# A change to a kernel

A Trainium2 kernel in raw Bass. Each change is traced through the code before it is run; then its result is given, and at the end why.

## The inputs

The reference program's inputs, by name, type and shape:

~~~text
x: float32 [16, 128, 256]
ctx_1024: float32 [16, 128, 256]
g_xattn: float32 [2]
g_ffn: float32 [2]
L0_xattn_Wq: float32 [256, 256]
L0_xattn_bq: float32 [256]
L0_xattn_Wk: float32 [256, 256]
L0_xattn_bk: float32 [256]
L0_xattn_Wv: float32 [256, 256]
L0_xattn_bv: float32 [256]
L0_xattn_Wo: float32 [256, 256]
L0_xattn_bo: float32 [256]
L0_ffn_shared_w1: float32 [512, 256]
L0_ffn_shared_w2: float32 [256, 512]
L0_ffn_expert_w1: float32 [8, 512, 256]
L0_ffn_expert_w2: float32 [8, 256, 512]
L0_ffn_router_w: float32 [8, 256]
L0_ffn_ln_gamma: float32 [256]
L0_ffn_ln_beta: float32 [256]
L1_xattn_gamma_media: float32 [256]
L1_xattn_beta_media: float32 [256]
L1_xattn_gamma_lat: float32 [256]
L1_xattn_beta_lat: float32 [256]
L1_xattn_Wq: float32 [256, 1024]
L1_xattn_bq: float32 [1024]
L1_xattn_Wkv: float32 [256, 2048]
L1_xattn_bkv: float32 [2048]
L1_xattn_Wo: float32 [1024, 256]
L1_xattn_bo: float32 [256]
L1_ffn_proj_w: float32 [8, 256]
L1_ffn_proj_b: float32 [8]
L1_ffn_expert_bias: float32 [8]
L1_ffn_fc1_w: float32 [8, 512, 256]
L1_ffn_fc1_b: float32 [8, 512]
L1_ffn_fc2_w: float32 [8, 256, 512]
L1_ffn_fc2_b: float32 [8, 256]
L1_ffn_sh1_w: float32 [1024, 256]
L1_ffn_sh1_b: float32 [1024]
L1_ffn_sh2_w: float32 [256, 1024]
L1_ffn_sh2_b: float32 [256]
~~~

## The kernel

This version passes the check below. Parts that the changes do not touch are left out, as marked.

~~~python
from contextlib import ExitStack
import concourse.bass as bass
from concourse import mybir
F32 = mybir.dt.float32
F32R = mybir.dt.float32r
BF16 = mybir.dt.bfloat16
I32 = mybir.dt.int32
U32 = mybir.dt.uint32
ALU = mybir.AluOpType
ACT = mybir.ActivationFunctionType
AX = mybir.AxisListType
P = 128
LN_EPS = 1e-5
PARTS3 = ((0, 0), (0, 1), (1, 0))
def at_least(eng, sem, value):
# ... lines 16 to 21 stand in the diff
    start = 0
    for n in range(1, len(used) + 1):
        if n == len(used) or used[n] != used[n - 1] + 1:
            pool.sem_clear(range(used[start], used[n - 1] + 1))
            start = n
def most_tiles(blocks, experts):
    return (blocks * P + experts * (P - 1)) // P
class Steps:
    def __init__(self, eng, sem, base=0):
        self.eng, self.sem, self.base, self.n = eng, sem, base, 0
    def step(self, ins):
        ins.then_inc(self.sem, 1)
        self.n += 1
        self.eng.wait_ge(self.sem, self.base + self.n)
def norm_length(twice):
    return 15 + (twice > 0)
def norm_step(dve, n, stats, mean, rstd, tmp, twice):
    a, b, v = tmp
    n = n if twice > 0 or n < 4 else n + 1
    if n == 0:
        dve.tensor_tensor(mean, stats[:, :, 1], stats[:, :, 4], ALU.add)
        dve.tensor_tensor(a, stats[:, :, 1], stats[:, :, 4], ALU.subtract)
        return dve.tensor_tensor(v, stats[:, :, 2], stats[:, :, 5], ALU.add)
    if n == 1:
# ... lines 46 to 67 left out
def program(nc, A, out):
    NB, S, D = A["x"].shape
# ... lines 70 to 72 left out
    def sb(name, shape, dt=F32, where=ctx, side="left"):
        return where.enter_context(nc.sbuf_tensor(name, shape, dt, side=side))
    def ps(name, shape, dt=F32, where=ctx):
        return where.enter_context(nc.psum_tensor(name, shape, dt))
    def sem(name, where=ctx):
        return where.enter_context(nc.semaphore(name))
    with ctx:
# ... lines 80 to 90 left out
        g = dict(nc=nc, A=A, sb=sb, ps=ps, sem=sem, NB=NB, D=D, KD=KD, x_sb=x_sb, ctx_sb=ctx_sb, ident=ident,
# ... lines 92 to 94 left out
        with ExitStack() as over, ExitStack() as ahead, ExitStack() as early:
            NE, F, _ = A["L0_ffn_expert_w1"].shape
            KF = F // P
            m0 = dict(w1t=sb("m0_w1t", [P, NE + 1, KD, F], F32R, early), w2t=sb("m0_w2t", [P, NE + 1, KF, D], F32R, early),
# ... lines 99 to 102 left out
                      xg=nc.dram_tensor("m0_sorted", (most_tiles(NB, NE) * P, D), F32, kind="Internal").ap())
# ... lines 104 to 108 left out
            m = dict(rows=rows, w1=sb("a1_wq", [P, 2, KD * KS * P], F32R), w2=sb("a1_wk", [P, 2, KS * D], F32R),
# ... lines 110 to 112 left out
        feed_forward_1(nc, A, sb, ps, sem, NB, D, KD, x_sb, ident, gates, x_stats, x_mean, x_rstd, nt, m1, m, out)
def attention_0(nc, A, sb, ps, sem, NB, D, KD, x_sb, ctx_sb, ident, gates, x_mean, x_rstd, c_mean, c_rstd,
                x_stats, c_stats, nt, m0, both):
    NH = 16
    HD = D // NH
    NG = 4
    NQK, NV = 3, 4
    NE, F = A["L0_ffn_expert_w1"].shape[:2]
    KF = F // P
    NHALF, NRAW = 2 * (NE + 1), 3
    w1t, w2t, s1, s2, ones, zeros, xg = (m0[n] for n in ("w1t", "w2t", "s1", "s2", "ones", "zeros", "xg"))
    with ExitStack() as c:
        W = {n: sb(f"a0_w{n}", [P, KD, D], F32, c) for n in "qkvo"}
# ... lines 126 to 153 left out
        psS = [ps(f"a0_psS{j}", [P, NG, P], F32, c) for j in range(2)]
        psT = [ps(f"a0_psT{j}", [P, NG, P], F32, c) for j in range(2)]
        psX = ps("a0_psX", [P, 4, P], F32, c)
        psQ = ps("a0_psQ", [P, 2, 2, P], F32, c)
        psO = ps("a0_psO", [P, 2, 2, P], F32, c)
        psV = ps("a0_psV", [P, 2, D], F32, c)
# ... lines 160 to 178 left out
        with nc.Block() as block:
            @block.sync
            def _(sp):
# ... lines 182 to 187 left out
                def load_w(n, key):
                    sp.dma_start(W[n][:], A["L0_xattn_" + key].rearrange("(k p) n -> p k n", p=P)).then_inc(s[f"w_in{n}"], 16)
# ... lines 190 to 259 left out
            def _(act):
# ... lines 261 to 272 left out
                def first_context():
                    act.wait_ge(s["c0_turned"], 1)
                    act.activation(xcT[0][:, 2:4, :], psX[:, 2:4, :], ACT.Copy).then_inc(s["c0_out"], 1)
                def first_rows():
                    act.wait_ge(s["tx_done"], 1)
                    act.activation(xcT[0][:, 0:2, :], psX[:, 0:2, :], ACT.Copy).then_inc(s["txc_done"], 1)
                def front(i):
                    act.wait_ge(s["tx_done"], i + 1)
                    at_least(act, s["qk_done"], i - 1)
                    act.activation(xcT[i % 2][:], psX[:], ACT.Copy).then_inc(s["txc_done"], 1)
                def project(i):
# ... lines 284 to 293 left out
                    if i == 0:
# ... lines 295 to 298 left out
                        queries_out(psT[0][:, 0:2, :]).then_inc(s["qk_out"], 1)
# ... lines 300 to 304 left out
                def maxima(i):
# ... lines 306 to 309 left out
                    for g in range(NG):
                        ins = act.activation(nmT[:, g, :], psX[:, 0, :], ACT.Identity, scale=pick[:, 0, g:g + 1])
                    ins.then_inc(s["nmc_done"], 1)
                def exps(i, ph):
# ... lines 314 to 316 left out
                    for r in (2 * ph, 2 * ph + 1):
                        ins = act.activation(pT[i % 2][:, r, :, :], psT[r % 2][:], ACT.Exp)
# ... lines 319 to 327 left out
                def keep(h):
                    e, w, _ = half(h)
                    act.wait_ge(s["turned"], h + 1)
                    dst = w1t[:, e, :, :].rearrange("p k f -> p (k f)") if w == 0 else w2t[:, e, :, :].rearrange("p k f -> p (k f)")
                    act.activation(dst, psQ[:].rearrange("p a m t -> p (a m t)").bitcast(BF16), ACT.Copy).then_inc(s["kept"], 1)
                def keep_scale(h):
                    e = half(h)[0]
                    act.wait_ge(s["spread"], second(h) + 1)
                    act.activation(s2[:, e, :], psX[:, 2:4, :].rearrange("p a t -> p (a t)"), ACT.Copy).then_inc(s["s2_done"], 1)
# ... lines 337 to 365 left out
            def _(dve):
# ... lines 367 to 401 left out
                def values(i):
# ... lines 403 to 408 left out
                    for par in range(2):
                        ins = dve.tensor_tensor(v2[i % NV][:, :, 3 * HD * par:3 * HD * par + HD],
                                                psV[:, 0, :].rearrange("p (n a d) -> p n a d", a=2, d=HD)[:, :, par, :],
# ... lines 412 to 443 left out
                def residual(i):
                    dve.wait_ge(s["y_done"], i + 1)
                    dve.wait_ge(s["resid_done"], i + 1)
                    dve.scalar_tensor_tensor(out=x_sb[:, i, :], in0=psV[:, 1, :], scalar=gates[:, 0:1],
# ... lines 448 to 552 left out
            def _(pe):
                rows = lambda r: slice(32 * r, 32 * r + 32)
                def turn_in(i):
# ... lines 556 to 562 left out
                    for n, src in enumerate((xn[i % 2], ctx_sb[:, i, :])):
                        for a in range(KD):
                            if n == 0 or i > 0:
                                ins = pe.transpose(psX[:, 2 * n + a, :], src[:, a * P:(a + 1) * P], ident[:])
                    ins.then_inc(s["tx_done"], 1)
                def first_context():
                    pe.wait_ge(s["c_in0"], 16)
                    for a in range(KD):
                        ins = pe.transpose(psX[:, 2 + a, :], ctx_sb[:, 0, a * P:(a + 1) * P], ident[:])
# ... lines 572 to 576 left out
                    for m in range(2):
                        for a in range(KD):
                            ins = pe.matmul(psQ[:, 1, m, :], W["k"][:, a, m * P:(m + 1) * P], xcT[0][:, 2 + a, :], start=(a == 0), stop=(a == KD - 1))
                    ins.then_inc(s["k0_done"], 1)
                def first_queries():
                    pe.wait_ge(s["txc_done"], 1)
                    pe.wait_ge(s["w_inq"], 16)
                    for m in range(2):
                        for a in range(KD):
                            ins = pe.matmul(psT[0][:, m, :], W["q"][:, a, m * P:(m + 1) * P], xcT[0][:, a, :], start=(a == 0), stop=(a == KD - 1))
                    ins.then_inc(s["qk_done"], 1)
                def value(i):
# ... lines 589 to 592 left out
                    for a in range(KD):
                        ins = pe.matmul(psV[:, 0, :], xcT[i % 2][:, 2 + a, :], W["v"][:, a, :], start=(a == 0), stop=(a == KD - 1))
                    ins.then_inc(s["v_done"], 1)
                def project(i):
                    at_least(pe, s["qk_out"], i)
                    at_least(pe, s["kept"], min(i - 1, NHALF))
                    for w, key in enumerate("qk"):
                        for m in range(2):
                            for a in range(KD):
                                ins = pe.matmul(psQ[:, w, m, :], W[key][:, a, m * P:(m + 1) * P], xcT[i % 2][:, 2 * w + a, :],
                                                start=(a == 0), stop=(a == KD - 1))
                    ins.then_inc(s["qk_done"], 1)
                def scores(i, ph, less, less_ph):
# ... lines 606 to 618 left out
                    for m in range(2):
# ... lines 620 to 622 left out
                        for g in (2 * m, 2 * m + 1) if then else ():
                            for r in other:
                                pe.matmul(psT[r % 2][:, g, :], km[lb][rows(r), m, g % 2, :], q[lb][rows(r), m, :],
                                          start=(g == 0), stop=False, skip_group_check=True)
                    if now:
                        ins.then_inc(s["s_done"], 1)
                    for r in other if then else ():
                        ins = pe.matmul(psT[r % 2][:], every[32 * r:32 * r + 2 * NG, :], nmT[32 * r:32 * r + 2 * NG, :, :],
                                        start=False, stop=True, skip_group_check=True)
                    if then:
                        ins.then_inc(s["st_done"], 1)
                def turn_maxima(i):
# ... lines 635 to 638 left out
                    pe.transpose(psX[:, 0, :], nmw[:].rearrange("p a b -> p (a b)").bitcast(F32), ident[:]).then_inc(s["nmt_done"], 1)
                def weigh(i):
# ... lines 641 to 646 left out
                    for par in range(2):
                        for m in range(2):
                            for r in range(NG):
                                n = 8 * m + 2 * r + par
                                pe.matmul(psO[rows(r), 0, m, :], v2[i % NV][:, n // 2, 2 * HD * par:2 * HD * (par + 1)], pT[i % 2][:, r, 2 * m + par, :],
                                          start=(m == 0 and par == 0), stop=(par == 1), skip_group_check=True)
                        for r in range(NG):
                            ins = pe.matmul(psO[rows(r), 1, :, :], ones2[:, par, :], both[:, r, par, :, :],
                                            start=False, stop=(par == 1), skip_group_check=True)
                    ins.then_inc(s["pv_done"], 1)
                def output(i):
# ... lines 658 to 662 left out
                    for a in range(KD):
                        if i == NB - 1:
                            pe.wait_ge(s["o_done"], i + 1 + a)
                        ins = pe.matmul(psV[:, 1, :], oT[i % 2][:, a, :], W["o"][:, a, :], start=(a == 0), stop=(a == KD - 1))
# ... lines 667 to 679 left out
                def spread(h):
# ... lines 681 to 684 left out
                    for n in range(KD):
                        ins = pe.transpose(psX[:, 2 + n, :], mag2[second(h) % 2][:, n:n + 1].to_broadcast([P, P]), ident[:])
# ... lines 687 to 702 left out
                        output(t - 3)
                    if there(t - 2):
                        weigh(t - 2)
                    if due(t) and t > 0:
                        turn_half(t)
                    scores(t + 1, 0, t - 1, 1)
                    if t == 0:
                        turn_half(t)
                def ending():
                    turn_maxima(NB - 2)
                    output(NB - 4)
                    scores(NB - 1, 1, NB - 2, 0)
                    weigh(NB - 3)
                    scores(NB, 0, NB - 2, 1)
                    spread(NB - 1)
                    turn_maxima(NB - 1)
                    turn_half(NB - 1)
                    output(NB - 3)
                    scores(NB, 1, NB - 1, 0)
                    weigh(NB - 2)
                    scores(NB, 1, NB - 1, 1)
                    turn_half(NB)
                    output(NB - 2)
                    weigh(NB - 1)
# ... lines 727 to 732 stand in the diff
                ending()
def prefix_steps(dve, s, src, bufs, n):
    a, b = src, bufs[0]
    shift, turn = 1, 0
    while shift < n:
        dve.tensor_copy(b[:, 0:shift], a[:, 0:shift])
        s.step(dve.tensor_tensor(b[:, shift:n], a[:, shift:n], a[:, 0:n - shift], ALU.add))
        turn += 1
        a, b = b, bufs[turn % 2]
        shift *= 2
    return a
def mixture_0(nc, A, sb, ps, sem, NB, D, KD, x_sb, ctx_sb, ident, gates, x_mean, x_rstd, c_mean, c_rstd,
              x_stats, c_stats, nt, over, ahead, cleared, m0):
    NE = A["L0_ffn_expert_w1"].shape[0]
    F = A["L0_ffn_expert_w1"].shape[1]
    KF = F // P
    NT = most_tiles(NB, NE)
    SH = NE
    w1t, w2t, s1, s2, gamma, beta, router, ones, upper, xg = (
        m0[n] for n in ("w1t", "w2t", "s1", "s2", "gamma", "beta", "router", "ones", "upper", "xg"))
    yg = nc.dram_tensor("m0_expert_out", (NT * P, D), F32, kind="Internal").ap()
    n_sb = sb("m0_n", [P, NB, D], F32, over, "right")
    prob = sb("m0_prob", [P, NB], F32, over, "right")
    pos = sb("m0_pos", [P, NB], U32, over, "right")
    NH = A["L1_xattn_bq"].shape[0] // P
    weights = dict(bq=sb("a1_bq", [P, NH], F32, over, "right"), bk=sb("a1_bk", [P, NH], F32, over, "right"),
                   bv=sb("a1_bv", [P, NH], F32, over, "right"), bo=sb("a1_bo", [P, D], F32, over, "right"),
                   gam=sb("a1_gam", [P, 2, D], F32, over, "right"), bet=sb("a1_bet", [P, 2, D], F32, over, "right"))
    with ExitStack() as c:
        owner = sb("m0_owner", [P, NT], I32, c)
        scattered = [sem(f"m0_scattered{i}") for i in range(2)]
        NIN, EARLY = 4, 3
# ... lines 765 to 771 left out
        front_0(nc, sb, ps, sem, NB, NT, D, KD, KF, NE, x_sb, ident, gates, x_stats, x_mean, x_rstd, nt, NB - 3, n_sb,
                prob, pos, owner, w1t, w2t, s1, s2, gamma, beta, router, ones, upper, xg, scattered, first_tiles, cleared)
        weights.update(o=sb("a1_rawo", [P, A["L1_xattn_Wo"].shape[0] // P, D], F32, over, "right"))
        centred = sb("a1_centred", [P, 2, D], F32, over, "right")
        kv = [sb(f"a1_kv{i}", [P, 2, D], F32, over, "right") for i in range(2)]
        weights.update(q=sb("a1_rawq", [P, KD, A["L1_xattn_Wq"].shape[1]], F32, ahead, "right"),
                       kv=sb("a1_rawkv", [P, KD, A["L1_xattn_Wkv"].shape[1]], F32, ahead, "right"))
        loaded = {n: sem(f"a1w_{n}_in", ahead) for n in ("q", "kv", "o", "small")}
        y = [sb(f"e0_y{i}", [P, D], F32, ahead, "right") for i in range(2)]
        vT = n_sb[:, NIN:NIN + NH, :]
        y_out = [sem(f"e0_out{i}", ahead) for i in range(2)]
        expert_tiles(nc, sb, ps, sem, NB, NT, D, KD, KF, SH, s2, s1, w1t, w2t, gamma, beta, ident, owner,
                     xg, yg, xin, x_in, EARLY, A, weights, loaded, y, y_out, vT, centred, kv, ctx_sb, c_mean, c_rstd)
    return dict(n_sb=n_sb, prob=prob, pos=pos, yg=yg, weights=weights, loaded=loaded, NT=NT, y_out=y_out, vT=vT, centred=centred, kv=kv)
def front_0(nc, sb, ps, sem, NB, NT, D, KD, KF, NE, x_sb, ident, gates, x_stats, x_mean, x_rstd, nt, normed_ahead, n_sb,
            prob, pos, owner, w1t, w2t, s1, s2, gamma, beta, router, ones, upper, xg, scattered, first_tiles, cleared):
    SH, NQ, PAIRS = NE, KF // 2, NB // 2
    SLOTS = 2
    with ExitStack() as c:
# ... lines 791 to 805 left out
        after, nown = sb("r0_after", [P, NT, NE], F32, c), sb("r0_nown", [P, NT], F32, c)
        psN = [ps(f"m0_psN{i}", [P, KD, 2, P], F32, c) for i in range(SLOTS)]
        psH = [[ps(f"s0_psH{i}{q}", [P, 2, 2 * P], F32, c) for q in range(NQ)] for i in range(2)]
        psY = [ps(f"s0_psY{i}", [P, 2, D], F32, c) for i in range(2)]
        psL = psY[0][:, 1, 0:NB * NE].rearrange("p (b e) -> p b e", e=NE)
        psR = psN[0][:].rearrange("p a b t -> p (a b t)")[:, 0:2 * NB * NE].rearrange("p (n b e) -> p n b e", n=2, e=NE)
        names = ("steps row_done turned h_done h_hi h_lo scored logits_out iota_done hot_done ranked shifted_done exp_done placed "
# ... lines 813 to 817 left out
        with nc.Block() as block:
# ... lines 819 to 831 left out
            def _(pe):
                def turn(i):
                    pe.wait_ge(s["row_done"], 2 * i + 2)
                    at_least(pe, s["h_done"], i - SLOTS + 1)
                    for a in range(KD):
                        for b in range(2):
                            ins = pe.transpose(psN[i % SLOTS][:, a, b, :], n_sb[:, 2 * i + b, a * P:(a + 1) * P], ident[:])
# ... lines 839 to 845 left out
                def up(i, b, first=False):
                    for q in range(NQ):
                        if not first:
                            pe.wait_ge(s["silu"], (i - 2) * NQ + q + 1)
                        for j in range(2):
                            t = 2 * q + j
                            for n, (a, part) in enumerate([(a, part) for a in range(KD) for part in range(2)]):
                                ins = pe.matmul(psH[b][q][:, j, :], w1t[:, SH, a, t * P:(t + 1) * P],
                                                hT[part][:, a, bass.ds(i * 2, 2), :].rearrange("p b t -> p (b t)"),
                                                start=(n == 0), stop=(n == 2 * KD - 1))
                        ins.then_inc(s["up"], 1)
                def down(i, b, first=False):
                    pe.wait_ge(s["g_lo"], i * NQ + NQ)
                    for j in range(2):
                        if not first:
                            pe.wait_ge(s["kept"], (i - 1) * 2 + j + 1)
                        for n, (t, part) in enumerate([(t, part) for t in range(KF) for part in range(2)]):
                            ins = pe.matmul(psY[j][:, 0, :], gs[b][part][:, t, j * P:(j + 1) * P], w2t[:, SH, t, :],
                                            start=(n == 0), stop=(n == 2 * KF - 1))
                        ins.then_inc(s["down"], 1)
                turn(0)
                turn(1)
                for i in range(2, PAIRS):
                    score(i - 2)
                    turn(i)
                    if i in (3, 5):
                        b = (i - 3) // 2
                        pe.wait_ge(s["h_lo"], b + 1)
# ... lines 874 to 894 stand in the diff
            def _(act):
                def stage_rows(i):
                    act.wait_ge(s["turned"], i + 1)
                    at_least(act, s["scored"], i - SLOTS + 1)
                    at_least(act, s["h_lo"], i - SLOTS + 1)
                    for a in range(KD):
                        ins = act.activation(h[i % SLOTS][:, a, :, :], psN[i % SLOTS][:, a, :, :], ACT.Identity, bias=beta[:, a:a + 1],
                                             scale=gamma[:, a:a + 1])
                    ins.then_inc(s["h_done"], 1)
                    act.wait_ge(s["h_done"], i + 1)
                    act.activation(hT[0][:, :, pair(i), :], h[i % SLOTS][:], ACT.Copy).then_inc(s["h_hi"], 1)
                def silu(i, b, first=False):
                    for q in range(NQ):
                        act.wait_ge(s["up"], i * NQ + q + 1)
                        if not first:
                            act.wait_ge(s["g_lo"], (i - 2) * NQ + q + 1)
                        for j in range(2):
                            t = 2 * q + j
                            ins = act.activation(g[b][:, t, :], psH[b][q][:, j, :], ACT.Silu, scale=s1[:, SH, t:t + 1])
                        ins.then_inc(s["silu"], 1)
                    for q in range(NQ):
                        own = slice(2 * q, 2 * q + 2)
                        act.wait_ge(s["silu"], i * NQ + q + 1)
                        if not first and q == 0:
                            act.wait_ge(s["down"], (i - 1) * 2)
                        act.activation(gs[b][0][:, own, :], g[b][:, own, :], ACT.Copy).then_inc(s["g_hi"], 1)
                for i in range(PAIRS):
# ... lines 922 to 926 left out
                for i in range(1, PAIRS // 2):
# ... lines 928 to 930 left out
            def _(dve):
# ... lines 932 to 937 left out
                def lower(i):
                    dve.wait_ge(s["h_hi"], i + 1)
                    dve.tensor_tensor(hT[1][:, :, pair(i), :], h[i % SLOTS][:], hT[0][:, :, pair(i), :].bitcast(F32), ALU.subtract)\
                       .then_inc(s["h_lo"], 1)
                def rows_in():
                    steps, ahead = norm_length(1), normed_ahead // 2
                    for i in range(PAIRS):
# ... lines 945 to 950 left out
                    for i in range(PAIRS - SLOTS, PAIRS):
                        lower(i)
                def choose():
                    dve.wait_ge(s["scored"], PAIRS)
# ... lines 955 to 996 left out
                def keep(i):
                    dve.wait_ge(s["added"], i)
                    for j in range(2):
                        dve.wait_ge(s["down"], i * 2 + j + 1)
                        dve.tensor_tensor(y[:, j, :], psY[j][:, 0, :], s2g[:], ALU.mult).then_inc(s["kept"], 1)
# ... lines 1002 to 1011 left out
                dve.tensor_scalar(s2g[:], s2[:, SH, :], gates[:, 2:3], None, ALU.mult).then_inc(s["s2g"], 1)
# ... lines 1013 to 1015 left out
                for j in range(2):
                    dve.tensor_tensor(y[:, j, :], psY[j][:, 0, :], s2g[:], ALU.mult).then_inc(s["kept"], 1)
# ... lines 1018 to 1023 left out
                for i in range(2, PAIRS // 2):
# ... lines 1025 to 1027 left out
                for b in range(2):
                    keep(PAIRS - 2 + b)
def expert_tiles(nc, sb, ps, sem, NB, NT, D, KD, KF, SH, s2, s1, w1t, w2t, gamma, beta, ident, owner,
                 xg, yg, xin, x_in, loaded_before, A, weights, loaded, y, y_out, vT, centred, kv, ctx_sb, c_mean, c_rstd):
    F = KF * P
    with ExitStack() as c:
        NIN = len(xin)
# ... lines 1035 to 1039 left out
        psA = [ps(f"e0_psA{i}", [P, KD, P], F32, c) for i in range(2)]
        psH = [ps(f"e0_psH{i}", [P, F], F32, c) for i in range(2)]
        psT = [ps(f"e0_psT{i}", [P, KF, P], F32, c) for i in range(2)]
        psY = [ps(f"e0_psY{i}", [P, D], F32, c) for i in range(2)]
        names = "turned scaled steps steps2 split up up_out turned2 silu split2 down y_done v_turned v_done centred normed".split()
        s = {n: sem(f"e0_{n}", c) for n in names}
        NV, NI1 = vT.shape[1] // 2, A["L1_xattn_Wq"].shape[1]
# ... lines 1047 to 1058 left out
        with nc.Block() as block:
# ... lines 1060 to 1101 left out
            def _(pe):
# ... lines 1103 to 1109 left out
                def up(j):
                    b = j % 2
                    e = pe.value_load(owner[0:1, j:j + 1], min_val=0, max_val=SH - 1)
                    pe.wait_ge(s["split"], j + 1)
                    at_least(pe, s["up_out"], j - 1)
                    for n, (a, part) in enumerate([(a, part) for a in range(KD) for part in range(2)]):
                        ins = pe.matmul(psH[b][:], hs[b][part][:, a, :], w1t[:, e, a, :], start=(n == 0), stop=(n == 2 * KD - 1))
                    ins.then_inc(s["up"], 1)
                def turn2(j):
# ... lines 1119 to 1121 left out
                    for t in range(KF):
                        ins = pe.transpose(psT[b][:, t, :], u[b][:, t * P:(t + 1) * P], ident[:])
                    ins.then_inc(s["turned2"], 1)
                def down(j):
                    b = j % 2
                    e = pe.value_load(owner[0:1, j:j + 1], min_val=0, max_val=SH - 1)
                    pe.wait_ge(s["split2"], j + 1)
                    at_least(pe, s["y_done"], j - 1)
                    for n, (t, part) in enumerate([(t, part) for t in range(KF) for part in range(2)]):
                        ins = pe.matmul(psY[b][:], gs[b][part][:, t, :], w2t[:, e, t, :], start=(n == 0), stop=(n == 2 * KF - 1))
# ... lines 1132 to 1155 left out
            def _(act):
# ... lines 1157 to 1169 left out
                def silu(j):
                    b = j % 2
                    e = act.value_load(owner[0:1, j:j + 1], min_val=0, max_val=SH - 1)
                    act.wait_ge(s["turned2"], j + 1)
                    at_least(act, s["split2"], j - 1)
                    for t in range(KF):
                        ins = act.activation(g[b][:, t, :], psT[b][:, t, :], ACT.Silu, scale=s1[:, e, t:t + 1])
                    ins.then_inc(s["silu"], 1)
                def values(n):
                    act.wait_ge(s["v_turned"], n + 1)
                    act.activation(vT[:, 2 * n:2 * n + 2, :].rearrange("p h d -> p (h d)"), psH[(NT + n) % 2][:], ACT.Copy)\
# ... lines 1181 to 1193 left out
            def _(dve):
# ... lines 1195 to 1208 left out
                def out(j):
                    b = j % 2
                    e = dve.value_load(owner[0:1, j:j + 1], min_val=0, max_val=SH - 1)
                    dve.wait_ge(s["down"], j + 1)
                    at_least(dve, y_out[b], j // 2 * 16)
                    dve.tensor_tensor(y[b][:], psY[b][:], s2[:, e, :], ALU.mult).then_inc(s["y_done"], 1)
# ... lines 1215 to 1238 left out
def attention_1(nc, A, sb, ps, sem, NB, D, KD, x_sb, ctx_sb, ident, gates, x_mean, x_rstd, c_mean, c_rstd,
# ... lines 1240 to 1242 left out
    NH = NI // DH
    PAIRS = NB // 2
    scale = float(DH) ** -0.5
    with ExitStack() as c:
        wq, wk = ([w[:, n, :].rearrange("p (k n) -> p k n", k=KD) for n in range(2)] for w in (m["w1"], m["w2"]))
        nw = [sb(f"a1_nw{n}", [P, KD, NH, D], F32R, c) for n in ("hi", "lo")]
        bq, bk, bv, bo, gam, bet = (begun["weights"][n] for n in "bq bk bv bo gam bet".split())
        centred, kv, vT = (begun[n] for n in ("centred", "kv", "vT"))
        results, prob, pos, made = (begun[n] for n in ("n_sb", "prob", "pos", "yg"))
        gathered = [sem(f"e0_gathered{i}") for i in range(NB)]
        READY, SOON = 2, 4
        ENTRIES = [(READY, SOON), (SOON, 2 * SOON), (2 * SOON, NB)]
        NT0, y_out = begun["NT"], begun["y_out"]
        def gather(pool, i):
            pool.indirect_dma_start(results[:, i, :], None, made, bass.IndirectOffsetOnAxis(ap=pos[:, i:i + 1], axis=0)).then_inc(gathered[i], 16)
        def combine(dve, i, combined):
            dve.wait_ge(gathered[i], 16)
            dve.scalar_tensor_tensor(out=x_sb[:, i, :], in0=results[:, i, :], scalar=prob[:, i:i + 1],
                                     in1=x_sb[:, i, :], op0=ALU.mult, op1=ALU.add).then_inc(combined, 1)
        def norm(dve, b, n, centre, normed):
            for m_, (src, mean) in enumerate(((ctx_sb, c_mean), (x_sb, x_mean))):
                ins = dve.scalar_tensor_tensor(out=centred[:, m_, :], in0=src[:, b, :], scalar=mean[:, b:b + 1],
                                               in1=gam[:, m_, :], op0=ALU.subtract, op1=ALU.mult)
            ins.then_inc(centre, 1)
            dve.wait_ge(centre, n)
            for m_, rstd in enumerate((c_rstd, x_rstd)):
                ins = dve.scalar_tensor_tensor(out=kv[b % 2][:, m_, :], in0=centred[:, m_, :], scalar=rstd[:, b:b + 1],
                                               in1=bet[:, m_, :], op0=ALU.mult, op1=ALU.add)
            ins.then_inc(normed, 1)
            dve.wait_ge(normed, n)
        with ExitStack() as r:
            rawq, rawkv, rawo = (begun["weights"][n] for n in ("q", "kv", "o"))
# ... lines 1275 to 1280 stand in the diff
            flat = lambda t: t.rearrange("p a n -> p (a n)")
            with nc.Block() as block:
                @block.sync
                def _(sp):
                    sp.wait_ge(small_in, 128)
                @block.tensor
                def _(pe):
                    pe.wait_ge(o_in, NH // 2 * 16)
                    for h in range(NH):
                        at_least(pe, s["n_out"], h - 2)
# ... lines 1291 to 1296 stand in the diff
                    act.activation(wk[0], rawkv[:, :, 0:NI], ACT.Copy).then_inc(s["k_hi"], 1)
                    for h in range(NH):
                        act.wait_ge(s["n_done"], h + 1)
                        act.activation(nw[0][:, :, h, :], psN[h % 3][:], ACT.Copy)
                        act.activation(made_nw[:, :, h, :], psN[h % 3][:], ACT.Copy).then_inc(s["n_out"], 1)
                @block.gpsimd
                def _(pool):
                    for b in range(2):
                        pool.wait_ge(y_out[b], (NT0 + 1 - b) // 2 * 16)
                    for i in range(SOON):
                        gather(pool, i)
                    pool.wait_ge(small_in, 128)
                    pool.tensor_copy(bvw[:], bv[:].unsqueeze(2).to_broadcast([P, NH, P]))
                @block.vector
                def _(dve):
                    k = Steps(dve, s["steps"])
                    dve.wait_ge(small_in, 128)
                    dve.wait_ge(q_in, NI // D * 16)
                    dve.tensor_scalar(bq[:], bq[:], scale, None, ALU.mult)
                    k.step(dve.tensor_scalar(flat(wq[0]), flat(rawq[:]), scale, None, ALU.mult))
                    dve.scalar_tensor_tensor(out=flat(wq[1]), in0=flat(rawq[:]), scalar=scale, in1=flat(wq[0]).bitcast(F32),
                                             op0=ALU.mult, op1=ALU.subtract)
                    dve.wait_ge(s["k_hi"], 1)
                    dve.tensor_tensor(wk[1], rawkv[:, :, 0:NI], wk[0].bitcast(F32), ALU.subtract)
# ... lines 1321 to 1351 left out
        NU = PAIRS * NH
# ... lines 1353 to 1355 left out
        psK, psQ = ps("a1_psK", [P, 2, 2 * P], F32, c), ps("a1_psQ", [P, 2, P], F32, c)
        psS = [ps(f"a1_psS{i}", [P, 2, 2 * P], F32, c) for i in range(2)]
        psT = ps("a1_psT", [P, 2, 2, P], F32, c)
        psU = [ps(f"a1_psU{i}", [P, KD, 2 * P], F32, c) for i in range(2)]
        psY = ps("a1_psY", [P, 2, D], F32, c)
# ... lines 1361 to 1364 left out
        psB = psY[:, 0, :]
        kv_turning = [psT[:], psU[1][:].rearrange("p k (m t) -> p k m t", m=2)]
        PER_UNIT = 2
        rawo = begun["weights"]["o"]
# ... lines 1369 to 1372 left out
        def coming(n, table):
            h, pair = n % NH, n // NH + 1
            return 2 * pair + table[h] if h in table and n < NU and pair < PAIRS else None
        def turned_before(n):
            return 2 + sum(coming(m, TURN_AT) is not None for m in range(min(n, NU)))
        with nc.Block() as block:
# ... lines 1379 to 1399 left out
            def _(pe):
# ... lines 1401 to 1409 left out
                def keys(n):
# ... lines 1411 to 1414 left out
                    for m, (a, (x, y)) in enumerate([(a, xy) for a in range(KD) for xy in PARTS3]):
                        ins = pe.matmul(psK[:].rearrange("p b t -> p (b t)"), wk[x][:, a, h * DH:(h + 1) * DH],
# ... lines 1417 to 1435 left out
                def turn(n, turned_kv):
# ... lines 1437 to 1439 left out
                    for b in range(2):
                        for kt in range(2):
                            ins = pe.transpose(psT[:, b, kt, :], probs[n % 2][:, b, kt * P:(kt + 1) * P], ident[:])
# ... lines 1443 to 1455 left out
                def output(ch):
# ... lines 1457 to 1463 left out
                    for hh in range(2):
                        for f in range(KD):
                            for x, y in PARTS3:
                                first = j == 0 and b == 0 and hh == 0 and f == 0 and (x, y) == PARTS3[0]
                                last = j == NH // 2 - 1 and hh == 1 and f == KD - 1 and (x, y) == PARTS3[2]
                                ins = pe.matmul(psY[:, b, :], u[ch % 2][x][:, f, hh * P:(hh + 1) * P], nw[y][:, f, 2 * j + hh, :],
                                                start=first, stop=last, skip_group_check=True)
                    ins.then_inc(s["y_done"], 1)
                def values_bias(part):
                    for h in (2 * part, 2 * part + 1):
                        ins = pe.matmul(psB, bvw[:, h, :], rawo[:, h, :], start=(h == 0), stop=(h == NH - 1))
                    if h == NH - 1:
                        ins.then_inc(s["b_done"], 1)
                turn_kv(0, 0)
                turn_kv(1, 0)
                values_bias(0)
                for n in range(UNITS):
                    if n < NU:
                        keys(n)
                    if 0 <= n - LAG_S < NU:
                        score(n - LAG_S)
                    if n < NU:
                        queries(n)
                    if n < NH // 2 - 1:
                        values_bias(n + 1)
                    if n == LAG_Y:
                        pe.wait_ge(s["n_lo"], NH)
                    if coming(n, TURN_AT) is not None:
                        turn_kv(coming(n, TURN_AT), n - LAG_T)
                    if n >= NU and 0 <= n - LAG_U < NCH:
                        weigh(n - LAG_U)
                    if 0 <= n - LAG_Y < NCH:
                        output(n - LAG_Y)
                    if n < NU and 0 <= n - LAG_U < NCH:
# ... lines 1498 to 1503 stand in the diff
                    pair, bb = divmod(b, 2)
                    act.wait_ge(s["kv_turned"], b + 1)
                    at_least(act, s["q_done"], (pair - 1) * NH)
                    if b == 2:
                        act.wait_ge(s["n_lo"], NH)
                    act.activation(kvT[pair % 2][0][:, :, bb, :, :].rearrange("p a m t -> p a (m t)"),
                                   kv_turning[b == 1].rearrange("p a m t -> p a (m t)"), ACT.Copy).then_inc(s["kv_hi"], 1)
                def stage_tokens(b):
                    pair, bb = divmod(b, 2)
                    at_least(act, s["normed"], b - 1)
                    at_least(act, s["u_done"], (pair - 1) * NH)
                    act.activation(tok[pair % 2][0][:, bb, :, :], kv[b % 2][:], ACT.Copy).then_inc(s["tok_hi"], 1)
                def keys(n):
                    act.wait_ge(s["k_done"], n + 1)
                    at_least(act, s["s_done"], n - 1)
                    act.activation(k_[n % 2][0][:], psK[:], ACT.Identity, bias=bk[:, n % NH:n % NH + 1]).then_inc(s["k_hi"], 1)
                def queries(n):
                    act.wait_ge(s["q_done"], n + 1)
                    act.activation(q[n % 2][0][:], psQ[:], ACT.Identity, bias=bq[:, n % NH:n % NH + 1]).then_inc(s["q_hi"], 1)
                def exps(n):
                    act.wait_ge(s["max_done"], n + 1)
                    at_least(act, s["t_done"], n - 1)
                    for b in range(2):
                        act.activation(probs[n % 2][:, b, :], psS[n % 2][:, b, :], ACT.Exp, bias=nmax[:, n % NM, b:b + 1],
                                       accum_out=sums[:, n % NM, b:b + 1]).then_inc(s["exp_done"], 1)
                def turn(n):
# ... lines 1530 to 1532 left out
                    act.activation(pT[gr % 2][0][:, :, :, hh, :], psT[:], ACT.Copy).then_inc(s["pt_hi"], 1)
# ... lines 1534 to 1537 left out
                def round_weights(w):
                    act.wait_ge(s["w1_in" if w == 0 else "w2_in"], 16)
                    act.wait_ge(s["q_done"], NU)
                    act.activation(m["w1" if w == 0 else "w2"][:, 0, :], raw[w], ACT.Copy).then_inc(s["w_hi"], 1)
# ... lines 1542 to 1598 left out
            def _(dve):
# ... lines 1600 to 1611 left out
                def keys(n):
                    dve.wait_ge(s["k_hi"], n + 1)
                    dve.scalar_tensor_tensor(out=k_[n % 2][1][:], in0=psK[:], scalar=bk[:, n % NH:n % NH + 1],
# ... lines 1615 to 1626 left out
                def turn(n):
                    gr, hh = divmod(n, 2)
                    dve.wait_ge(s["pt_hi"], n + 1)
                    dve.tensor_tensor(pT[gr % 2][1][:, :, :, hh, :], psT[:], pT[gr % 2][0][:, :, :, hh, :].bitcast(F32),
# ... lines 1631 to 1634 left out
                def residual(pair):
# ... lines 1636 to 1638 left out
                    dve.scalar_tensor_tensor(out=own, in0=psY[:], scalar=gates[:, 1:2], in1=own,
# ... lines 1640 to 1645 left out
                def lower_weights(w):
                    dve.wait_ge(s["w_hi"], w + 1)
                    own = m["w1" if w == 0 else "w2"]
# ... lines 1649 to 1661 left out
                def chain(n):
                    if n == 0:
                        dve.wait_ge(s["stats_done"], PAIRS - 1)
# ... lines 1665 to 1670 left out
                def lower_product(h):
                    dve.tensor_tensor(nw[1][:, :, h, :], made_nw[:, :, h, :], nw[0][:, :, h, :].bitcast(F32), ALU.subtract)\
# ... lines 1673 to 1726 left out
def sorted_tokens(nc, A, NB, D):
    NE = A["fc1_T"].shape[0]
    NTOK = NB * P
    CAP = -(-(-(-NTOK * 2 // NE) * 5) // 4)
    return dict(NE=NE, CAP=CAP, xr=nc.dram_tensor("m1_tokens", (NTOK, D), F32, kind="Internal").ap(),
                yg=nc.dram_tensor("m1_results", (2 * NTOK + NE * CAP, D), F32, kind="Internal").ap())
def feed_forward_1(nc, A, sb, ps, sem, NB, D, KD, x_sb, ident, gates, x_stats, x_mean, x_rstd, nt, m1, m, out):
    NE, CAP, xr, yg = (m1[n] for n in ("NE", "CAP", "xr", "yg"))
    F, KS = A["fc1_T"].shape[2], A["sh1_T"].shape[1] // P
    NTOK, NSLOT = NB * P, NE * CAP
    PAIRS, NQ, KF, NT, HALF = NB // 2, KS // 2, F // P, CAP // P, CAP // 2
    NC, NG, NY = 2 * KF, 4, 4
    assert CAP % P == 0 and HALF <= 512 and KD * F == KF * D and NQ == NG
    rows_sb, b2s, ones, upper, b1, proj, pb, eb = (m[n] for n in ("rows", "b2s", "ones", "upper", "b1", "proj", "pb", "eb"))
    with ExitStack() as c:
        turned = sb("m1_turned", [P, 2 * KD * NB * P], F32R, c)
        hT = [turned[:, n * KD * NB * P:(n + 1) * KD * NB * P].rearrange("p (k b t) -> p k b t", k=KD, b=NB) for n in range(2)]
        w1 = [m["w1"][:, n, :].rearrange("p (k f) -> p k f", k=KD) for n in range(2)]
# ... lines 1745 to 1751 left out
        xw1 = [[m["w1"][:, i, n * KD * F:(n + 1) * KD * F] for n in range(2)] for i in range(2)]
# ... lines 1753 to 1782 left out
        psH = [ps(f"f1_psH{i}", [P, 4 * P], F32, c) for i in range(NQ)]
        psY = [ps(f"f1_psY{i}", [P, 2, D], F32, c) for i in range(2)]
        psX = [ps(f"f1_psX{i}", [P, 4 * P], F32, c) for i in range(2)]
# ... lines 1786 to 1806 left out
        psL = psY[0][:, 1, 0:NB * NE].rearrange("p (b e) -> p b e", e=NE)
        psC = psX[0][:, 0:CANDS * NE].rearrange("p (c e) -> p c e", e=NE)
        psR = psX[1][:].rearrange("p (n m b e) -> p n m b e", n=2, m=2, e=NE)
        psW = psX[1][:, 0:2 * TILES].rearrange("p (a t) -> p a t", a=2)
        LAST, SLOTS = NB - 2, 3
        BESIDE = (6, 9, 12)
        banks = (psX[0][:, 0:D], psX[1][:, 0:D], psY[1][:, 0, :])
        psN = lambda i: banks[i % SLOTS].rearrange("p (a t) -> p a t", a=KD)
        names = ("row_done n_turned h_done h_hi h_lo scored up gelu g_hi g_lo down kept steps iota_done bits_done biased sigmoid counted count_out marked ranked "
# ... lines 1816 to 1818 left out
        w1_in, w2_in = ([sem(f"f1_{n}_in{i}", c) for i in range(2)] for n in ("w1", "w2"))
# ... lines 1820 to 1846 left out
        assert FIRST_ROUND + ROUNDS + len(PLACING) <= PAIRS * PER_PAIR - 4
# ... lines 1848 to 1852 left out
        with nc.Block() as block:
# ... lines 1854 to 1891 left out
                    own = slice(j * PG, (j + 1) * PG)
                    sp.wait_ge(s["combined"], NB + (j + 1) * PG)
                    sp.dma_start(out[own].rearrange("b p d -> p b d"), x_sb[:, own, :]).then_inc(s["out_done"], 16)
                sp.wait_ge(s["out_done"], GROUPS * 16)
            @block.tensor
            def _(pe):
                def up(i, q):
                    if q == 0:
                        pe.wait_ge(s["h_lo"], 2 * i + 2)
                    at_least(pe, s["gelu"], (i - 1) * NQ + q + 1)
                    tiles = slice(2 * i, 2 * i + 2)
                    for j in range(2):
                        t = 2 * q + j
                        for n, (a, (x, y_)) in enumerate([(a, xy) for a in range(KD) for xy in PARTS3]):
                            ins = pe.matmul(psH[q][:, j * 2 * P:(j + 1) * 2 * P], w1[x][:, a, t * P:(t + 1) * P],
                                            hT[y_][:, a, tiles, :].rearrange("p b t -> p (b t)"), start=(n == 0), stop=(n == 3 * KD - 1))
                    ins.then_inc(s["up"], 1)
                def down(i, j):
                    pe.wait_ge(s["g_lo"], i * NQ + NQ)
                    at_least(pe, s["kept"], (i - 1) * 2 + j + 1)
                    for n, (t, (x, y_)) in enumerate([(t, xy) for t in range(KS) for xy in PARTS3]):
                        ins = pe.matmul(psY[j][:, 0, :], gs[i % 2][x][:, t, j * P:(j + 1) * P], w2[y_][:, t, :],
                                        start=(n == 0), stop=(n == 3 * KS - 1))
                    ins.then_inc(s["down"], 1)
# ... lines 1916 to 1921 stand in the diff
                    elif what == "sum":
                        pe.wait_ge(s["marked"], 1)
                        for n, which_sum in enumerate((upper, ones)):
                            ins = pe.matmul(psX[1][:, n * 2 * NB * NE:(n + 1) * 2 * NB * NE], which_sum[:],
                                            marks[:].rearrange("p m b e -> p (m b e)"), start=True, stop=True)
                        ins.then_inc(s["ranked"], 1)
                    elif what in ("spread 1", "list"):
                        pe.wait_ge(s["tiled"], 1)
                        for chunk_ in (0, 1) if what == "spread 1" else (2, 3):
                            pe.wait_ge(s["spread"], chunk_ + 1)
                            for n in range(chunk_ * SETS // CHUNKS, (chunk_ + 1) * SETS // CHUNKS):
                                ins = pe.matmul(psW, one_row[:, n, :], named[:, n, :, :], start=(n == 0), stop=(n == SETS - 1))
                        if what == "list":
                            ins.then_inc(s["listed"], 1)
                def turn_row(i):
                    at_least(pe, s["row_done"], i - LAST + 1)
                    at_least(pe, s["h_lo"], i - SLOTS + 1)
                    for a in range(KD):
                        ins = pe.transpose(psN(i)[:, a, :], rows_sb[:, i, a * P:(a + 1) * P], ident[:])
                    ins.then_inc(s["n_turned"], 1)
                def score(i):
                    pe.wait_ge(s["h_done"], i + 1)
                    for a in range(KD):
                        ins = pe.matmul(psL[:, i, :], h[i % NY][:, a, :], proj[:, a, :], start=(a == 0), stop=(a == KD - 1))
# ... lines 1946 to 1955 left out
                def turn(e, t):
# ... lines 1957 to 1961 left out
                    for a in range(KD):
                        ins = pe.transpose(psX[n % 2][:, a * P:(a + 1) * P], xin[e % 2][:, t, a * P:(a + 1) * P], ident[:])
                    ins.then_inc(s["turned"], 1)
                for i in range(PAIRS):
                    for q in range(NQ):
                        if i + 1 < PAIRS:
# ... lines 1968 to 1970 left out
                    for j in range(2):
                        down(i, j)
                        aside(i, j + 2)
                        if i == PAIRS - 1:
# ... lines 1975 to 1988 left out
                def xdown(e, t):
# ... lines 1990 to 1996 left out
                    for k, (f, (x, y_)) in enumerate([(f, xy) for f in range(KF) for xy in PARTS3]):
                        ins = pe.matmul(psY[n % 2][:, 0, :], xgs[e % 2][x][:, f, t * P:(t + 1) * P], xw2[e % 2][y_][:, f * D:(f + 1) * D],
                                        start=(k == 0), stop=(k == 3 * KF - 1))
                    ins.then_inc(s["xdown"], 1)
                pe.wait_ge(s["gelu"], PAIRS * NQ)
# ... lines 2002 to 2012 left out
            def _(act):
# ... lines 2014 to 2031 left out
                def turn(e, t):
# ... lines 2033 to 2035 left out
                    act.activation(xT[e % 2][0][:, :, t * P:(t + 1) * P], psX[n % 2][:, 0:KD * P].rearrange("p (a t) -> p a t", a=KD),
# ... lines 2037 to 2047 left out
                def stage_row(i):
                    act.wait_ge(s["n_turned"], i + 1)
                    at_least(act, s["scored"], i - NY + 1)
                    act.activation(h[i % NY], psN(i), ACT.Copy).then_inc(s["h_done"], 1)
                    act.activation(hT[0][:, :, i, :], psN(i), ACT.Copy).then_inc(s["h_hi"], 1)
# ... lines 2053 to 2058 left out
                for i in range(PAIRS):
# ... lines 2060 to 2062 left out
                act.wait_ge(s["up"], PAIRS * NQ)
# ... lines 2064 to 2121 left out
            def _(dve):
# ... lines 2123 to 2127 left out
                def keep(i, j):
                    n = 2 * i + j
                    dve.wait_ge(s["down"], n + 1)
                    dve.scalar_tensor_tensor(out=x_sb[:, n, :], in0=psY[j][:, 0, :], scalar=gates[:, 3:4], in1=x_sb[:, n, :],
# ... lines 2132 to 2134 left out
                def stage_row(i):
                    dve.wait_ge(s["h_hi"], i + 1)
                    dve.tensor_tensor(hT[1][:, :, i, :], psN(i), hT[0][:, :, i, :].bitcast(F32), ALU.subtract).then_inc(s["h_lo"], 1)
# ... lines 2138 to 2301 left out
                def turn(e, t):
                    n, cols = e * NT + t, slice(t * P, (t + 1) * P)
                    dve.wait_ge(s["xt_hi"], n + 1)
                    dve.tensor_tensor(xT[e % 2][1][:, :, cols], psX[n % 2][:, 0:KD * P].rearrange("p (a t) -> p a t", a=KD),
# ... lines 2306 to 2312 left out
                def put(e, t):
# ... lines 2314 to 2316 left out
                    dve.tensor_tensor(y[n % NY][:], psY[n % 2][:, 0, :], xb2[:, e, :], ALU.add).then_inc(s["y_done"], 1)
# ... lines 2318 to 2330 left out
                for i in range(PAIRS):
                    more = i + 1 < PAIRS
# ... lines 2333 to 2402 left out
~~~

## The check

Each version is built for the chip and then run in the instruction-level simulator with its race detector on. The run must end, and the outputs must be finite and agree with the reference within bounds. A version can fail by a data race, a semaphore race, a deadlock, NaN or inf, wrong values, a read of memory that it has not written, or a refusal by the build. The simulator fills memory that was never written with NaN and refuses most reads of bytes that still belong to an earlier tile.

## Change 1, to the kernel above

~~~diff
--- before.py
+++ after.py
@@ -16,6 +16,9 @@
     if isinstance(value, int) and value <= 0:
         return
     eng.wait_ge(sem, value)
+def unread(pe, out, left, right, times):
+    for n in range(times):
+        pe.matmul(out, left, right, start=True, stop=True, skip_group_check=True)
 def recycle(nc, pool, cleared):
     used = sorted(set(nc.released_uncleared_semaphores) - cleared)
     cleared.update(used)
@@ -727,6 +730,7 @@
                     output(NB - 1)
                     turn_half(NB + 1)
                     spread(NB + 1)
+                    unread(pe, psT[0][:, 0:2, :].rearrange("p g t -> p (g t)"), W["o"][:, 0, 0:P], W["o"][:, 0, :], 5)
                 first_context()
                 for t in range(-2, NB - 1):
                     step(t)
@@ -874,21 +878,26 @@
                         up(b, b, True)
                 score(PAIRS - 2)
                 score(PAIRS - 1)
+                pe.wait_ge(s["h_lo"], PAIRS)
+                shared = (w1t[:, SH, 0, 0:P], w1t[:, SH, 0, :])
+                unread(pe, psY[1][:].rearrange("p n d -> p (n d)"), *shared, 7)
                 pe.wait_ge(s["hot_done"], 1)
-                pe.wait_ge(s["h_lo"], PAIRS)
                 flat = hot[:].rearrange("p b e -> p (b e)")
                 for n, which_sum in enumerate((upper, ones)):
                     ins = pe.matmul(psR[:, n].rearrange("p b e -> p (b e)"), which_sum[:], flat, start=True, stop=True)
                 ins.then_inc(s["ranked"], 1)
                 pe.wait_ge(s["logits_out"], 1)
+                unread(pe, psY[1][:].rearrange("p n d -> p (n d)"), *shared, 3)
                 down(0, 0, True)
                 up(2, 0)
+                unread(pe, psN[1][:].rearrange("p a b t -> p (a b t)"), *shared, 6)
                 down(1, 1)
                 up(3, 1)
                 for i in range(1, PAIRS // 2 - 1):
                     for b in range(2):
                         down(i * 2 + b, b)
                         up(i * 2 + b + 2, b)
+                unread(pe, psN[1][:].rearrange("p a b t -> p (a b t)"), *shared, 9)
                 for b in range(2):
                     down(PAIRS - 2 + b, b)
             @block.scalar
@@ -1275,6 +1284,7 @@
             made_nw = sb("a1_made_nw", [P, KD, NH, D], F32, r)
             bvw = sb("a1_bvw", [P, NH, P], F32, r)
             psN = [ps(f"a1_psN{i}", [P, KD, D], F32, r) for i in range(3)]
+            psZ = ps("a1_psZ", [P, D], F32, r)
             names = "k_hi steps combined stats_done n_done n_out centred".split()
             s = {n: sem(f"a1w_{n}", r) for n in names}
             q_in, kv_in, o_in, small_in = (begun["loaded"][n] for n in ("q", "kv", "o", "small"))
@@ -1291,6 +1301,7 @@
                         for a in range(KD):
                             ins = pe.matmul(psN[h % 3][:, a, :], vT[:, h, a * P:(a + 1) * P], rawo[:, h, :], start=True, stop=True)
                         ins.then_inc(s["n_done"], 1)
+                    unread(pe, psZ[:], vT[:, 0, 0:P], rawo[:, 0, :], 10)
                 @block.scalar
                 def _(act):
                     act.wait_ge(kv_in, 2 * NI // D * 16)
@@ -1498,6 +1509,7 @@
                         weigh(n - LAG_U)
                     if 0 <= n - LAG_T < NU:
                         turn(n - LAG_T, turned_before(n + 1))
+                unread(pe, psK[:].rearrange("p b t -> p (b t)"), nw[0][:, 0, 0, 0:P], nw[0][:, 0, 0:2, :].rearrange("p h d -> p (h d)"), 8)
             @block.scalar
             def _(act):
                 def stage_kv(b):
@@ -1916,6 +1928,8 @@
                 def aside(i, slot):
                     what, r = asides(i, slot)
                     if what == "round":
+                        if r < 2:
+                            unread(pe, psX[1][:], w1[0][:, 0, 0:P], w1[0][:, 0, 0:4 * P], 7 if r == 0 else 5)
                         pe.wait_ge(s["counted"], r + 1)
                         pe.matmul(psX[0][:, 0:CANDS * NE], ones[:], count[:].rearrange("p c e -> p (c e)"), start=True, stop=True)\
                           .then_inc(s["count_out"], 1)
~~~

### Trace

1. The diff, in order.
 - New helper `unread`: plain matmuls with `start=True, stop=True`, and no wait or increment.
 - attention_0 `ending()`: 5 matmuls into half of `psT[0]`, reading `W["o"]`.
 - front_0: the `h_lo` wait moves before `hot_done`; 7 and 3 matmuls into `psY[1]`, 6 and 9 into `psN[1]`, reading `w1t[:, SH, 0]`.
 - attention_1, inner block: new PSUM tensor `psZ`, 10 matmuls reading `vT` and `rawo`.
 - attention_1, main block: 8 matmuls into `psK`, reading `nw[0]`.
 - feed_forward_1 `aside`: 7 (r=0) or 5 (r=1) matmuls into `psX[1]`, placed before the `counted` wait.

2. Shapes. `psX` in attention_0 holds 2 + KD chunks in four, so KD = 2 and D = 256. `psT[0][:, 0:2, :]` is 256 fp32 columns against `W["o"][:, 0, :]` of 256. In front_0 the flattened `psY[1]` is 2·256 = 512 columns and `psN[1]` 2·2·128 = 512; `w1t[:, SH, 0, :]` has F columns. `assert KD * F == KF * D` holds identically, so F needs another source: `psH` of `[P, F]` in expert_tiles takes one matmul, so F ≤ 512, and `psH[i][q]` with NQ = KF // 2 alongside psN (2 banks) and psY (2) leaves 4 banks, so KF = 4 and F = 512 fits all of them. `psK` is 512 and `nw[0][:, 0, 0:2, :]` is 2·256 = 512. `psX[1]` is 4·128 = 512, and `w1[0]` has KS·128 columns per k with KS = 2·NQ = 8, so 0:512 exists. The Trainium skill's PSUM page limits a matmul to one 2 KiB bank; each output is at most exactly that. Each operand pair shares a dtype: F32 with F32, or F32R with F32R.

3. Does the `psT[0]` write in attention_0 meet a late reader? The last reader is `exps(NB-1, 1)`, r = 2, on ACT: `act.activation(pT[i % 2][:, r, :, :], psT[r % 2][:], ACT.Exp)`. In `ending()`, `weigh(NB - 1)` uses `pT[i % 2][:, r, ...]` for all four r, then `output(NB - 1)` follows, and only then `unread`. The wait inside `weigh` is left out, but its operand is that very `pT`, so in the passing kernel it must be ordered after those Exps. `W["o"]` is read by the same PE in `output`, so it is loaded. Closed by `weigh(NB - 1)`.

4. What runs after these five, with no increment on them? The block ends, and `W["o"]` lies in the context `c`, which is released. Buffers of the next phase may reuse it. Ordering there rests on the end of `nc.Block()`, whose code is not printed; the next phase's reads of PE results come from later PE instructions, which complete in program order. The same question holds for the tails in steps 8 and 9. No printed line breaks it, so it remains an unproved point.

5. Does the moved wait in front_0 deadlock? PE now waits `h_lo >= PAIRS` after `score(PAIRS - 1)`. DVE's `rows_in` ends with `for i in range(PAIRS - SLOTS, PAIRS): lower(i)`, each waiting only `h_hi`. ACT reaches `h_hi` from `turned`, and from `scored` at i - 1, both issued by PE before this point, and from `h_lo` at i - 1, which DVE's earlier `lower(i - 2)` raises. `choose`, which waits `scored`, is a separate function from `rows_in`. Both waits were required before the `psR` matmuls anyway. It closes.

6. `psY[1]`: `psL` is `psY[0][:, 1, ...]`, another bank. The first 7 and the next 3 both precede `down(0, 0, True)`, the first print of anything in `psY[1]`; DVE reads it only after `down` reaches 2. The `start=True` clearing of the bank's bits touches no open group, because `down` starts afresh with `start=(n == 0)`. `w1t[:, SH]` was already read by `up(b, b, True)` at i = 3 and 5, so its bytes are written.

7. `psN[1]`: its readers are ACT's `stage_rows` on odd pairs. `lower(i)` waits `h_hi`, which follows `h_done`, so the moved `pe.wait_ge(s["h_lo"], PAIRS)` puts every such read before the 6 and the 9. `psR` lives in `psN[0]`, so DVE may read ranks meanwhile in its own bank. `psN` 2, `psH` 4 and `psY` 2 make eight full banks, so no alias arises. That closes it.

8. `psZ`: three `psN` of 2·256·4 = 2048 bytes are three banks; `psZ` adds 1 KiB. It sits in `r`, closed before `psK` and its companions open. Operands: `vT[:, 0, 0:P]` and `rawo[:, 0, :]` are the h = 0, a = 0 operands of the preceding loop. Does a gather overwrite `vT` meanwhile? `vT = n_sb[:, NIN:NIN + NH, :]` starts at row 4, and this block gathers `range(SOON)`, rows 0 to 3. Rows 4 and up are gathered in the next block, so this again rests on the block's end. No overlap inside the block.

9. `psK` tail: the last readers are ACT and DVE `keys(NU-1)`, writing `k_[n % 2][0]` and `[1]`. PE's `score(NU-1)` consumes both parts, and the loop continues for the lag units after it. Only then come the 8. `nw[0]` was waited through `n_lo >= NH` at `n == LAG_Y`. Closed by `score`.

10. `psX[1]` in `aside`. Round 0 now writes it before `pe.wait_ge(s["counted"], r + 1)`. Who may still read it? `banks` gives row i bank i % 3, so index 1 is `psX[1]`. Take NB = 16 as an example: row 13 is its last row, read by ACT twice and by DVE in `stage_row`, which raises `h_lo` to 14. `turn_row(15)` waits only `h_lo >= 13`. `score(15)` waits `h_done >= 16`, which settles ACT's earlier reads (ACT is strict FIFO) but not DVE's. The placement of turning against the pair loop is in left-out lines.

11. Can anything else on PE order DVE's row 13 before round 0? `down(0, j)` waits `g_lo >= NQ`; `up(i + 1, 0)` waits `h_lo >= 2(i+1)+2`. If `FIRST_ROUND` falls after `down(0, 0)`, and DVE lowers the last gelu quarter of pair 0 after its rows, the order holds through the in-order DVE. `FIRST_ROUND` and that DVE order are left out. So this is a possible race, neither shown nor excluded.

12. Round 1: PE has passed `counted >= 1`, which DVE makes from all logits, so `psX[1]` is idle if DVE lowers its rows before it counts. `psR` and `psW` use `psX[1]` only from "sum" on, after the rounds, and "sum" restarts with `start=True`. `w1[0]` is overwritten as `xw1` only for the experts; `act.wait_ge(s["up"], PAIRS * NQ)` is later than rounds 0 and 1 wherever those precede `up(PAIRS-1, NQ-1)`, and the assert leaves room for the remaining rounds and placing.

13. Weighing. No result is read from any added matmul, and no wait was added that can hang. Space and shapes fit. The riskiest access is round 0 into `psX[1]`; the likely closing line is `down`'s `pe.wait_ge(s["g_lo"], i * NQ + NQ)` together with the row waits. If it does not cover row 13, a data race in PSUM comes first. The forecast is a pass, with that race as the main alternative.

Verdict before the run: it passes the check (chance of passing: 68 in 100).

### Result

The version passed the check. It also gave the right result on a Trainium2 chip.

## Why change 1 passed

A near version failed with a data race:

~~~text
PsumBankConflict: PSUM bank conflict (core 0): DVE READ(a0_psV) and the earlier PE WRITE(a0_psV) both use PSUM bank 7, partitions 0-31, and nothing orders them: the earlier instruction is PE instruction #1271 and engine DVE is only synchronized with PE instructions through #1256.
Prior Instruction I-3400 :  PE Matmult out=[dt.float32@a0_psV_set:[[512, 128], [1, 256]]] in=[dt.float32@a0_wo_set:[[512, 128], [1, 256]], dt.float32@a0_wo_set:[[512, 128], [1, 128]]] start_tensor_calc=True stop_tensor_calc=True tile_size=(128, 128) tile_position=(0, 0) 
[cut]
~~~

From that version to this one:

~~~diff
--- before.py
+++ after.py
@@ -731,5 +731,5 @@
                     turn_half(NB + 1)
                     spread(NB + 1)
-                    unread(pe, psV[:, 0, :], W["o"][:, 0, 0:P], W["o"][:, 0, :], 5)
+                    unread(pe, psT[0][:, 0:2, :].rearrange("p g t -> p (g t)"), W["o"][:, 0, 0:P], W["o"][:, 0, :], 5)
                 first_context()
                 for t in range(-2, NB - 1):
~~~

The place where the near version broke is the tail of `ending()`: five matmuls with no wait of their own, issued after `output(NB - 1)`. They now write `psT[0]`. Its last printed reader is the Exp at `r = 2`, which makes a slice of `pT`. `weigh(NB - 1)` multiplies by that `pT` and stands before `output(NB - 1)` on the same engine. The wait inside `weigh` is left out, but a race-free passing kernel must have that order by then, so the tail already stands behind that read.

The near version wrote `psV[:, 0, :]` instead. `psV` is 2·256·4 = 2048 bytes, one whole bank. `output` fills `psV[:, 1, :]`, and DVE's `residual` reads that half after `y_done`. The other half is other bytes but the same bank. The message says this: a DVE read and the earlier PE write of `a0_psV`, both in bank 7, with DVE synchronized only through PE #1256 and the write at #1271. The reader is likely `residual`; the message does not name its line.

The deciding rule is in the message and on the PSUM page of the Trainium skill: two engines need ordering per bank and quadrant, even at disjoint columns. In the passing kernel no printed line of this block writes that bank after the last `output`.

The trace in hindsight. The forecast was right. Step 3 decided it: it followed the last Exp on `psT[0]` through `pT` to `weigh(NB - 1)`. It did not weigh the bank of `psV`, and step 13 put the greatest risk at round 0 in `psX[1]`, away from the place the near run shows to be fragile. Step 3 leaned on a wait inside `weigh` that is left out, and steps 4 and 8 on the unprinted end of a block. Steps 10 and 11 left row 13 against round 0 open because `FIRST_ROUND` and DVE's order are not printed; step 12 partly guessed where the rounds fall. The result settles these doubts for the checker: no race was reported. The chip result was also right, though one correct run does not prove an order.

To carry over. When matmuls whose results nobody reads are added after the last real work, pick a PSUM bank whose every reader is already behind a wait that the same engine has passed; an unused half of a bank still being read is not free.
